# A change to a kernel

A Trainium2 kernel in raw Bass. Each change is traced through the code before it is run; then its result is given, and at the end why.

## The inputs

From the reference program:

~~~python
kernel_name = 'mk_metaformer_d1_conv_nchw1024_r4_504821'
~~~

The reference program's inputs, by name, type and shape:

~~~text
x: float32 [8, 256, 16, 16]
L0_conv_w1: float32 [8, 8]
L0_conv_b1: float32 [8]
L0_conv_gn_gamma: float32 [8]
L0_conv_gn_beta: float32 [8]
L0_conv_w_dw: float32 [8, 1, 3, 3]
L0_conv_b_dw: float32 [8]
L0_conv_w_pw: float32 [8, 8]
L0_conv_b_pw: float32 [8]
L0_conv_w_fp: float32 [8, 8]
L0_conv_b_fp: float32 [8]
L0_ffn_Wg: float32 [256, 8]
L0_ffn_W1: float32 [8, 256, 1024]
L0_ffn_b1: float32 [8, 1024]
L0_ffn_W2: float32 [8, 1024, 256]
L0_ffn_b2: float32 [8, 256]
~~~

## The kernel

This version passes the check below. Parts that the changes do not touch are left out, as marked.

~~~python
from contextlib import ExitStack
import numpy as np
import concourse.bass as bass
from concourse import mybir
ALU = mybir.AluOpType
ACT = mybir.ActivationFunctionType
AX_X = mybir.AxisListType.X
F32 = mybir.dt.float32
F16 = mybir.dt.float16
I32 = mybir.dt.int32
U32 = mybir.dt.uint32
U8 = mybir.dt.uint8
P = 128
B, C, H, W = 8, 256, 16, 16
PX = H * W
NTOK = B * PX
NBLK = NTOK // P
CG = 8
HALVES = C // P
NT = B * HALVES
PAD = H + 2
KW = W // 2 + 1
NF = H * KW
NMIX = 2 * NF + H + W
TAPS = 3
E, F, TOP_K = 8, 1024, 2
DC, FC = C // P, F // P
SLOTS_MOST = NTOK * TOP_K
TILES = SLOTS_MOST // P + E - 1
TCOL = TILES + 1
TROWS = NTOK + P
EPS_C, EPS_G = 1e-6, 1e-5
XS, WS, HS, GS = 64.0, 256.0, 16.0, 16384.0
LOW = -3e38
PIECE = DC * F
EXPERT = 4 * PIECE
EARLY = 4
FIRST = SLOTS_MOST // P // E
QUARTERS = 4
NQ = E * QUARTERS
QF = F * DC // 2
NSTG = 4
QUARTERS_FIRST = QUARTERS
QUARTERS_AHEAD = QUARTERS + 1
UNROLL = 4
LEAD = 3
NBIAS = 4
LATE_ROWS = B - 2
MULTIPLES = 1.5 * P * 2 ** 23
DVE_GATES = 12
POOL_PADS = 6
TINY = 1e-30
def _columns(widths):
    at, out = 0, {}
    for name, n in widths:
        out[name] = slice(at, at + n)
        at += n
    return out, at
CONST, NCONST = _columns([("ident", P), ("blocks", P), ("resize", H), ("own", CG),
                          ("tiles", TCOL), ("before", E * E), ("steps", NBLK), ("token", NBLK), ("rev", E),
                          ("spare", 1), ("minusrow", 1), ("spread", P), ("dft", DC * NMIX)])
C16, NC16 = _columns([("ident", P), ("earlier", P), ("ones", P), ("bias", P), ("iota", P), ("tiles", TCOL)])
PAR, NPAR = _columns([("w1", CG), ("wpw", CG), ("wdw", 9), ("b1", 1), ("gamma", 1), ("beta", 1),
                      ("bdw", 1), ("bpw", 1), ("bfp", 1), ("betarow", CG), ("wfp", CG * CG),
                      ("bpwrow", P), ("wg", HALVES * E), ("b1e", E * FC)])
def build(nc, x_tok, const, const16, params, w1, w2, b2, out):
    with ExitStack() as ctx:
        def sb(name, shape, dt=F32):
            return ctx.enter_context(nc.sbuf_tensor(name, shape, dt))
        def sem(name):
            return ctx.enter_context(nc.semaphore(name))
        xn_rows = nc.dram_tensor("xn_rows", [TROWS, 2 * C], F16, kind="Internal").ap()
# ... lines 73 to 90 left out
        cst = sb("cst", [P, NCONST])
        c16 = sb("c16", [P, NC16], F16)
        par = sb("par", [P, NPAR])
        b2t = sb("b2t", [P, NBIAS, C])
        b1t = sb("b1t", [P, NBIAS, FC])
        perm = sb("perm", [P, E], U32)
        def view(at, n, dt=F32):
            v = fb[:, at:at + n]
            return v if dt is F32 else v.bitcast(dt)
# ... lines 100 to 106 left out
        def place(n, at, size):
            return wt[:, n * EXPERT + at:n * EXPERT + at + size]
# ... lines 109 to 152 left out
        fm = sb("fm", [P, NT, H])
        tmv = sb("tmv", [P, NBLK, 2])
        trs = sb("trs", [P, NBLK])
        trs64 = sb("trs64", [P, NBLK])
        lg = sb("lg", [P, NBLK, E])
# ... lines 158 to 174 left out
        ps = ctx.enter_context(nc.psum_tensor("ps", [P, 8, 512], F32))
        QB, WB = [6, 7], [0, 1]
        xT_ps = ps[:, 0, 0:256].bitcast(F16)
        def h_ps(s):
            return ps[:, 1 + 2 * s:3 + 2 * s, :].rearrange("p b n -> p (b n)")
        def y_ps(s):
            return ps[:, 5 + s, :]
# ... lines 182 to 211 left out
        gate_mm = sem("gate_mm")
        gate_sig = sem("gate_sig")
        gate_row = sem("gate_row")
        gated_done = sem("gated_done")
        gate_col = sem("gate_col")
        small_ready = sem("small_ready")
        small_mm = sem("small_mm")
        exp_in = sem("exp_in")
        exp_done = sem("exp_done")
        tapw_done = sem("tapw_done")
        coef_done = sem("coef_done")
        taps_mm = sem("taps_mm")
        shift_done = sem("shift_done")
        map_done = sem("map_done")
        sig_done = sem("sig_done")
        z_done = sem("z_done")
        zt_done = sem("zt_done")
        t_done = sem("t_done")
        xn_done = sem("xn_done")
        trs_done = sem("trs_done")
        tables_set = sem("tables_set")
        xhi_done = sem("xhi_done")
        xlo_done = sem("xlo_done")
        logit_mm = sem("logit_mm")
        logit_done = sem("logit_done")
        sigl_done = sem("sigl_done")
        sel_done = sem("sel_done")
        prefix_mm = sem("prefix_mm")
        pay_done = sem("pay_done")
        hot_done = sem("hot_done")
        table_mm = sem("table_mm")
        table_done = sem("table_done")
        spare_zero = sem("spare_zero")
        g_in = [sem(f"g_in{i}") for i in range(UNROLL)]
        add_out = sem("add_out")
        xT_mm = sem("xT_mm")
        xT_done = sem("xT_done")
        l1_mm = sem("l1_mm")
        gelu_done = sem("gelu_done")
        hhi_done = sem("hhi_done")
        h_done = sem("h_done")
        ylo_done = sem("ylo_done")
        l2_mm = sem("l2_mm")
        y_done = sem("y_done")
        def quarter(h, part):
            at, q = h // QUARTERS * EXPERT, h % QUARTERS
            if q < DC:
                return wt[:, at + part * PIECE + q * F:at + part * PIECE + (q + 1) * F]
            at += 2 * PIECE + (q - DC) * 2 * QF
            return wt[:, at:at + 2 * QF].rearrange("p (f v d) -> p f v d", v=2, d=C)[:, :, part, :]
        def quarters_at(n):
            first = QUARTERS_FIRST if n == 0 else n + QUARTERS_AHEAD
            return range(first, min(n + QUARTERS_AHEAD + 1, NQ))
        def slot_of(u):
            return u if u < 4 else u % 2
        def staged(h):
            piece = stg[:, h % NSTG, :]
            return piece if h % QUARTERS < DC else piece.rearrange("p (f d) -> p f d", d=C)
        w1_dram = w1.rearrange("e (c p) f -> e p c f", p=P)
        w2_dram = w2.rearrange("e (c p) d -> e p c d", p=P)
        out_rows = out[0:NTOK, :].rearrange("(k p) c -> p k c", p=P)
        xn_dram = xn_rows[0:NTOK, :].rearrange("(k p) c -> p k c", p=P)
        x_dram = x_tok.rearrange("(k p) c -> p k c", p=P)
        col = lambda name, k=0: par[:, PAR[name].start + k:PAR[name].start + k + 1]
        cc = lambda name: cst[:, CONST[name]]
        inner = lambda t0, n: xln_pad[:, t0:t0 + n, 1:1 + H, 1:1 + W]
        block = ctx.enter_context(nc.Block())
        @block.sync
        def _(sp):
            sp.dma_start(x_t := xt[:, 0:4, :], x_dram[:, 0:4, :]).then_inc(x_in[0], 16)
            sp.dma_start(par[:, :], params).then_inc(const_in, 16)
            sp.dma_start(cst[:, :], const).then_inc(const_in, 16)
            sp.dma_start(c16[:, :], const16).then_inc(const_in, 16)
            for q in range(1, 4):
                sp.dma_start(xt[:, 4 * q:4 * q + 4, :], x_dram[:, 4 * q:4 * q + 4, :]).then_inc(x_in[q], 16)
            sp.wait_ge(spare_zero, 1)
            sp.dma_start(xn_rows[NTOK:TROWS, :], zrow).then_inc(spare_set, 16)
            sp.dma_start(out[NTOK:TROWS, :], zrow.bitcast(F32)).then_inc(spare_set, 16)
            place, expert = sp.alloc_register("place"), sp.alloc_register("expert")
            def load(h):
                if h % QUARTERS == 0:
                    sp.reg_load(expert, perm[0:1, h // QUARTERS:h // QUARTERS + 1].bitcast(I32))
                e = sp.snap(expert, min_val=0, max_val=E - 1)
                if h >= NSTG:
                    sp.wait_ge(lo_done, h - NSTG + 1)
                q = h % QUARTERS
                if q < DC:
                    src = w1_dram[bass.ds(e, 1), :, q, :].rearrange("e p f -> (e p) f")
                else:
                    n = FC // 2
                    src = w2_dram[bass.ds(e, 1), :, (q - DC) * n:(q - DC + 1) * n, :].rearrange("e p c d -> (e p) c d")
                sp.dma_start(staged(h), src).then_inc(stg_in[h % NSTG], 16)
            tile_place, tile_expert = sp.alloc_register("tile_place"), sp.alloc_register("tile_expert")
            def biases(i):
                sp.reg_load(tile_place, texp[0:1, i:i + 1])
                at = sp.snap(tile_place, min_val=0, max_val=E - 1)
                sp.reg_load(tile_expert, perm[0:1, bass.ds(at, 1)].bitcast(I32))
                e = sp.snap(tile_expert, min_val=0, max_val=E - 1)
                if i >= NBIAS:
                    sp.wait_ge(y_done, i - NBIAS + 1)
                sp.dma_start(b1t[:, i % NBIAS, :], params[:, bass.ds(e * FC + PAR["b1e"].start, FC)])\
                    .then_inc(bias_in[i % NBIAS], 16)
                sp.dma_start(b2t[:, i % NBIAS, :], b2[0:1, bass.ds(e * C, C)].broadcast_to([P, C]))\
                    .then_inc(bias_in[i % NBIAS], 16)
            def rows_out(b):
                sp.wait_ge(xhi_done, 2 * b + 2)
                sp.wait_ge(xlo_done, 2 * b + 2)
                sp.dma_start(xn_dram[:, 2 * b:2 * b + 2, :], xrow[:, 2 * b:2 * b + 2, :]).then_inc(xn_out, 16)
            for b in range(B):
                sp.wait_ge(t_done, b + 1)
                sp.dma_start(out_rows[:, 2 * b:2 * b + 2, :], xt[:, 2 * b:2 * b + 2, :]).then_inc(t_out, 16)
            for b in range(B - NSTG + 1):
                rows_out(b)
            sp.wait_ge(perm_done, 1)
            for h in range(NSTG):
                load(h)
                if h + 1 < NSTG:
                    rows_out(B - NSTG + 1 + h)
            sp.wait_ge(table_done, 2)
            for i in range(NBIAS):
                biases(i)
            for h in range(NSTG, quarters_at(0)[-1] + NSTG + 1):
                load(h)
            for n in range(1, TILES):
                if n + NBIAS - 1 < TILES:
                    biases(n + NBIAS - 1)
                for h in quarters_at(n):
                    if h + NSTG < NQ:
                        load(h + NSTG)
            sp.wait_ge(add_out, 16 * TILES)
        @block.gpsimd
        def _(pool):
            nc.gpsimd.memset(late[:, NBLK * C:NBLK * C + NT * PAD * PAD], 0.0).then_inc(pad_zero, 1)
            nc.gpsimd.memset(zrow, 0.0).then_inc(spare_zero, 1)
            nc.gpsimd.memset(fb[:, 1824:2848], 0.0)
            nc.gpsimd.memset(fb[:, 0:1024], 0.0).then_inc(pad_zero, 1)
            g = nc.gpsimd
            pool.wait_ge(pad_zero, 2)
            def rows_lo(b):
                for k in (2 * b, 2 * b + 1):
                    pool.wait_ge(xhi_done, k + 1)
                    g.tensor_tensor(out=xrow[:, k, C:2 * C], in0=xn[:, k, :], in1=xrow[:, k, 0:C],
                                    op=ALU.subtract).then_inc(xlo_done, 1)
            for b in range(POOL_PADS):
                pool.wait_ge(tr_copied, b + 1)
                g.tensor_copy(inner(2 * b, 2), xc[:, b % 2, :].rearrange("p (t h w) -> p t h w", t=2, w=W))\
                    .then_inc(padded, 1)
            g.tensor_scalar(by_row, c16[:, C16["iota"]].unsqueeze(2).broadcast_to([P, P, NBLK]), -1.0, 0.0,
                            ALU.mult, ALU.add).then_inc(tables_set, 1)
            for t in range(NT):
                pool.wait_ge(gate_sig, t // CG + 1)
                if t == 0:
                    pool.wait_ge(padded, POOL_PADS)
                    pool.wait_ge(tr_copied, B)
                g.tensor_tensor(
                    out=gated[:, t].rearrange("p (h w) -> p h w", w=W), in0=xln_pad[:, t, 1:1 + H, 1:1 + W],
                    in1=sg[:, t, 0:H].unsqueeze(2).broadcast_to([P, H, W]), op=ALU.mult).then_inc(gate_row, 1)
            for t in range(DVE_GATES, NT):
                pool.wait_ge(gate_row, t + 1)
                gv = gated[:, t].rearrange("p (h w) -> p h w", w=W)
                g.tensor_tensor(out=gv, in0=gv, in1=sg[:, t, H:H + W].unsqueeze(1).broadcast_to([P, H, W]),
                                op=ALU.mult).then_inc(gate_col, 1)
            for u in range(NT // 2):
                if u == 0:
                    pool.wait_ge(fm_done, 1)
                if u >= 2:
                    pool.wait_ge(map_done, u - 1)
                for s in range(2):
                    t = 2 * u + s
                    g.tensor_tensor(
                        out=rf[:, u % 2, s * PX:(s + 1) * PX].rearrange("p (i j) -> p i j", j=W),
                        in0=cc("resize").unsqueeze(2).broadcast_to([P, H, W]),
                        in1=fm[:, t, :].unsqueeze(1).broadcast_to([P, H, W]), op=ALU.mult).then_inc(rf_done, 1)
            for b in range(B):
                rows_lo(b)
            pool.wait_ge(table_done, 1)
            pool.wait_ge(spare_set, 32)
            pool.wait_ge(t_out, 16 * B)
            pool.wait_ge(xn_out, 16 * B)
            def gather(i):
                g = i % UNROLL
                if i >= UNROLL:
                    pool.wait_ge(xT_mm, i - (UNROLL - 1))
                nc.gpsimd.indirect_dma_start(
                    out=xg[:, g, :], out_offset=None, in_=xn_rows,
                    in_offset=bass.IndirectOffsetOnAxis(ap=idx[:, i:i + 1].bitcast(U32), axis=0),
                ).then_inc(g_in[g], 16)
            def add(i):
                if i > 0:
                    pool.wait_ge(add_out, 16 * i)
                pool.wait_ge(y_done, i + 1)
                nc.gpsimd.indirect_dma_start(
                    out=out, out_offset=bass.IndirectOffsetOnAxis(ap=idx[:, i:i + 1].bitcast(U32), axis=0),
                    in_=yb[:, i % 2, :], in_offset=None, compute_op=ALU.add).then_inc(add_out, 16)
            for i in range(LEAD):
                gather(i)
            for i in range(TILES + LEAD):
                if i >= LEAD:
                    add(i - LEAD)
                if i + LEAD < TILES:
                    gather(i + LEAD)
        @block.scalar
        def _(act):
            def split_hi(h):
                act.wait_ge(stg_in[h % NSTG], 16 * (h // NSTG + 1))
                nc.scalar.activation(quarter(h, 0), staged(h), ACT.Copy, scale=WS).then_inc(hi_done, 1)
            def deviation(dst, var, eps, done):
                nc.scalar.activation(dst, var, ACT.Sqrt, bias=eps[:, 0:1]).then_inc(done, 1)
            act.wait_ge(eps_set, 1)
            for b in range(2):
                act.wait_ge(var_c, b + 1)
                deviation(dev[:, 2 * b:2 * b + 2], mv[:, 2 * b:2 * b + 2, 1], eps_c, dev_c)
            act.wait_ge(exp_in, 1)
            nc.scalar.activation(prow[:, 2 * CG:3 * CG], prow[:, CG:2 * CG], ACT.Exp).then_inc(exp_done, 1)
            for b in range(B):
                if b + 2 < B:
                    act.wait_ge(var_c, b + 3)
                    deviation(dev[:, 2 * b + 4:2 * b + 6], mv[:, 2 * b + 4:2 * b + 6, 1], eps_c, dev_c)
                act.wait_ge(tr_done, b + 1)
                if b >= 2:
                    act.wait_ge(padded, b - 1)
                if b >= POOL_PADS:
                    nc.scalar.activation(inner(2 * b, 2), ps[:, b % 2, :].rearrange("p (t h w) -> p t h w", t=2, w=W),
                                         ACT.Copy)
                nc.scalar.activation(xc[:, b % 2, :], ps[:, b % 2, :], ACT.Copy).then_inc(tr_copied, 1)
                for t in (2 * b, 2 * b + 1):
                    act.wait_ge(dft_done, t + 1)
                    if t >= 2:
                        act.wait_ge(mag_done, t - 1)
                    nc.scalar.activation(rc[:, t, :], ps[:, 2 + t % 2, 2 * NF:NMIX], ACT.Copy)
                    nc.scalar.activation(sq[:, t % 2, :], ps[:, 2 + t % 2, 0:2 * NF], ACT.Square).then_inc(sq_done, 1)
            def shift(u):
                act.wait_ge(taps_mm, u + 1)
                if u >= 4:
                    act.wait_ge(map_done, u - 3 if u < 6 else u - 1)
                for r in range(TAPS):
                    q = slice(32 * r, 32 * r + 32)
                    src, dst, n = max(r - 1, 0), max(1 - r, 0), H - abs(r - 1)
                    a = nc.scalar.activation(
                        shifted[slot_of(u)][q, :].rearrange("p (t h w) -> p t h w", t=2, w=W)[:, :, dst:dst + n, :],
                        ps[q, QB[u % 2], :].rearrange("p (t h w) -> p t h w", t=2, w=W)[:, :, src:src + n, :],
                        ACT.Copy)
                a.then_inc(shift_done, 1)
            act.wait_ge(gate_mm, 1)
            for g in range(2):
                n = NT // 2
                nc.scalar.activation(sg[:, g * n:(g + 1) * n, :],
                                     ps[:, 4, g * 256:(g + 1) * 256].rearrange("p (t n) -> p t n", t=n),
                                     ACT.Sigmoid, bias=col("b1"), scale=1.0 / H).then_inc(gate_sig, 1)
            shift(0)
            act.wait_ge(exp_in, 2)
            nc.scalar.activation(s2r[:, 1, :], s2r[:, 0, :], ACT.Exp).then_inc(exp_done, 1)
            shift(1)
            shift(2)
            act.wait_ge(mag_done, NT)
            nc.scalar.activation(mag, mag, ACT.Sqrt).then_inc(root_done, 1)
            shift(3)
            act.wait_ge(var_g, 1)
            deviation(grs[:, :], gmv[:, :, 1], eps_g, dev_g)
            def sigmoids(u):
                act.wait_ge(map_done, u + 1)
                for t in (2 * u, 2 * u + 1):
                    if t == 0:
                        act.wait_ge(coef_done, 5)
                    if t >= 2:
                        act.wait_ge(z_done, t - 1)
                    nc.scalar.activation(sig[:, t % 2, :], ps[:, WB[u % 2], (t % 2) * PX:(t % 2 + 1) * PX],
                                         ACT.Sigmoid, bias=bias[:, t:t + 1]).then_inc(sig_done, 1)
            def rows_hi(b):
                act.wait_ge(trs_done, 1 if b < LATE_ROWS else 2)
                for k in (2 * b, 2 * b + 1):
                    nc.scalar.activation(xn[:, k, :], xt[:, k, :], ACT.Identity, bias=shift64[:, k:k + 1],
                                         scale=trs64[:, k:k + 1]).then_inc(xn_done, 1)
                for k in (2 * b, 2 * b + 1):
                    act.wait_ge(xn_done, k + 1)
                    nc.scalar.activation(xrow[:, k, 0:C], xn[:, k, :], ACT.Copy).then_inc(xhi_done, 1)
            def deviations(b, n):
                act.wait_ge(var_t, b + n)
                deviation(trs[:, 2 * b:2 * (b + n)], tmv[:, 2 * b:2 * (b + n), 1], eps_g, dev_t)
            for u in range(B):
                sigmoids(u)
                if u in (0, 1, 4, 5):
                    shift(u + 4 if u < 2 else u + 2)
            deviations(0, LATE_ROWS)
            for b in range(LATE_ROWS - 1):
                rows_hi(b)
            deviations(LATE_ROWS, B - LATE_ROWS)
            for b in range(LATE_ROWS - 1, B):
                rows_hi(b)
            act.wait_ge(logit_done, 2)
            nc.scalar.activation(sgl[:, :, :], lg[:, :, :], ACT.Sigmoid).then_inc(sigl_done, 1)
            for h in range(QUARTERS_FIRST):
                split_hi(h)
            nc.scalar.activation(scrap[:, :], eps_c, ACT.Gelu_apprx_tanh)
            for n in range(TILES):
                s = n % 2
                if n == 0:
                    act.wait_ge(table_mm, 2)
                for h in quarters_at(n):
                    split_hi(h)
                act.wait_ge(bias_in[n % NBIAS], 32 * (n // NBIAS + 1))
                act.wait_ge(l1_mm, n + 1)
                if n >= 2:
                    act.wait_ge(h_done, n - 1)
                for f in range(FC):
                    a = nc.scalar.activation(hid[:, s, f * P:(f + 1) * P], h_ps(s)[:, f * P:(f + 1) * P],
                                             ACT.Gelu_apprx_tanh, bias=b1t[:, n % NBIAS, f:f + 1],
                                             scale=1.0 / (XS * WS))
                a.then_inc(gelu_done, 1)
        @block.tensor
        def _(pe):
            ident = cc("ident")
            dft = cc("dft").rearrange("p (c n) -> p c n", c=DC)
            pe.wait_ge(const_in, 48)
            pe.wait_ge(small_ready, 1)
            for a in range(HALVES):
                m = pe.matmul(ps[:, 5, 0:E], w1d[:, :], par[:, PAR["wg"].start + a * E:PAR["wg"].start + (a + 1) * E],
                              start=(a == 0), stop=(a == HALVES - 1))
            m.then_inc(small_mm, 1)
            def x_logits(b):
                if b == 0:
                    pe.wait_ge(small_ready, 2)
                pe.wait_ge(tr_copied, b + 1)
                for k in range(2):
                    o = (2 * b + k) * E
                    for a in range(HALVES):
                        m = pe.matmul(ps[:, 7, o:o + E], xc[:, b % 2, a * PX + k * P:a * PX + (k + 1) * P],
                                      wgc[:, a, :], start=(b == 0 and k == 0 and a == 0), stop=(a == HALVES - 1),
                                      skip_group_check=True)
                if b == B - 1:
                    m.then_inc(x_logit_mm, 1)
            for b in range(B):
                pe.wait_ge(ln_done, b + 1)
                if b >= 2:
                    pe.wait_ge(tr_copied, b - 1)
                for a in range(HALVES):
                    for k in range(2):
                        m = pe.transpose(ps[:, b % 2, (2 * a + k) * P:(2 * a + k + 1) * P],
                                         xln_tok[:, 2 * b + k, a * P:(a + 1) * P], ident)
                m.then_inc(tr_done, 1)
                for a in range(HALVES):
                    t = 2 * b + a
                    if t >= 2:
                        pe.wait_ge(sq_done, t - 1)
                    for k in range(2):
                        m = pe.matmul(ps[:, 2 + t % 2, 0:NMIX], xln_tok[:, 2 * b + k, a * P:(a + 1) * P],
                                      dft[:, k, :], start=(k == 0), stop=(k == 1))
                    m.then_inc(dft_done, 1)
                if b > 0:
                    x_logits(b - 1)
            x_logits(B - 1)
            pe.wait_ge(sq_done, NT)
            pe.matmul(ps[:, 4, :], w1d[:, :], rc[:, :, :].rearrange("p t n -> p (t n)"),
                      start=True, stop=True).then_inc(gate_mm, 1)
            pe.wait_ge(tapw_done, 1)
            pe.wait_ge(padded, POOL_PADS)
            pe.wait_ge(tr_copied, B)
            def taps(u):
                if u >= 2:
                    pe.wait_ge(shift_done, u - 1)
                for k in range(TAPS):
                    m = pe.matmul(ps[0:96, QB[u % 2], :], tapw[:, k, :],
                                  xln_pad[:, 2 * u:2 * u + 2, 1:1 + H, k:k + W],
                                  start=(k == 0), stop=(k == TAPS - 1))
                m.then_inc(taps_mm, 1)
            def rest(u):
                if u >= 2:
                    pe.wait_ge(sig_done, 2 * u - 2)
                pe.wait_ge(shift_done, u + 1)
                pe.matmul(ps[:, WB[u % 2], :], cst[0:96, CONST["spread"]], shifted[slot_of(u)][0:96, :],
                          start=True, stop=False)
                for t in (2 * u, 2 * u + 1):
                    pe.wait_ge(coef_done, t + 1 if t < 4 else t + 2)
                    pe.matmul(ps[:, WB[u % 2], (t % 2) * PX:(t % 2 + 1) * PX], coefw[:, t % 4, :], gated[:, t, :],
                              start=False, stop=False)
                pe.wait_ge(rf_done, 2 * u + 2)
                pe.matmul(ps[:, WB[u % 2], :], wfpd[:, :], rf[:, u % 2, :], start=False, stop=True)\
                    .then_inc(map_done, 1)
            taps(0)
            pe.wait_ge(small_ready, 3)
            pe.matmul(ps[0:NT, 5, 128:256], dwm[:, :], wpwd[:, :], start=True, stop=False)
            pe.matmul(ps[0:NT, 5, 128:256], ones_row[0:1, 0:NT],
                      par[0:1, PAR["bpwrow"]], start=False, stop=True).then_inc(small_mm, 1)
            for u in range(1, 4):
                taps(u)
            pe.wait_ge(small_ready, 4)
            pe.transpose(ps[:, 5, 256:256 + NT], s2r[:, 2, :], ident[0:NT, 0:NT]).then_inc(small_mm, 1)
            taps(4)
            pe.wait_ge(small_ready, 5)
            pe.matmul(ps[:, 5, 288:288 + NT], cc("blocks"), bterm[:, :], start=True, stop=True).then_inc(small_mm, 1)
            taps(5)
            def back(b):
                if b == 0:
                    pe.wait_ge(gate_sig, 2)
                if b >= 2:
                    pe.wait_ge(t_done, b - 1)
                pe.wait_ge(z_done, 2 * b + 2)
                for k in range(2):
                    for a in range(HALVES):
                        m = pe.transpose(ps[:, 2 + b % 2, (2 * k + a) * P:(2 * k + a + 1) * P],
                                         z[:, 2 * b + a, k * P:(k + 1) * P], ident)
                m.then_inc(zt_done, 1)
                for k in range(2):
                    o = (2 * b + k) * E
                    for a in range(HALVES):
                        m = pe.matmul(ps[:, 4, o:o + E], z[:, 2 * b + a, k * P:(k + 1) * P], wgc[:, a, :],
                                      start=(b == 0 and k == 0 and a == 0), stop=(a == HALVES - 1), skip_group_check=True)
                if b == B - 1:
                    m.then_inc(logit_mm, 1)
            for u in range(NT // 2):
                rest(u)
                if 1 <= u < 3:
                    taps(u + 5)
                if u >= 2:
                    back(u - 2)
            for b in range(B - 2, B):
                back(b)
            pe.wait_ge(sel_done, 1)
            ones16, before16 = c16[:, C16["ones"]], c16[:, C16["earlier"]]
            selv = sel16[:, :, :].rearrange("p k e -> p (k e)")
            pre = ps[:, 5, 0:(NBLK + 1) * E].rearrange("p (k e) -> p k e", e=E)
            pe.matmul(pre[:, 0:NBLK, :], before16, sel16[:, :, :], start=True, stop=False, skip_group_check=True)
            for k in range(NBLK):
                n = NBLK - k
                m = pe.matmul(pre[:, k + 1:NBLK + 1, :], ones16,
                              sel16[:, k:k + 1, :].broadcast_to([P, n, E]), start=False, stop=(k == NBLK - 1),
                              skip_group_check=True)
            m.then_inc(prefix_mm, 1)
            def table(v, bank):
                for k in range(2 * NBLK):
                    if k % NBLK == 0:
                        pe.wait_ge(hot_done, k // NBLK + 1 if v == 0 else 3)
                    m = pe.matmul(ps[:, bank, 0:2 * TCOL], hot[:, k // NBLK, :, k % NBLK], pay[:, v:v + 2, :, k],
                                  start=(k == 0), stop=(k == 2 * NBLK - 1))
                m.then_inc(table_mm, 1)
            table(0, 7)
            pe.wait_ge(table_done, 2)
            ident16 = c16[:, C16["ident"]]
            def turn(n):
                g = n % UNROLL
                pe.wait_ge(g_in[g], 16 * (n // UNROLL) + 16)
                for c in range(4):
                    m = pe.transpose(xT_ps[:, c * P:(c + 1) * P], xg[:, g, c * P:(c + 1) * P], ident16)
                m.then_inc(xT_mm, 1)
            expert = [pe.alloc_register(f"expert{n}") for n in range(UNROLL)]
            def load_expert(n):
                pe.reg_load(expert[n % UNROLL], texp[0:1, n:n + 1])
            def piece(e, at, n):
                return wbytes[:, bass.ds(e * (2 * EXPERT) + 2 * at, 2 * n)].bitcast(F16)
            def step(n):
                s = n % 2
                one, two = n < TILES, n >= 2
                if n % FIRST == 0 and n < FIRST * E:
                    pe.wait_ge(lo_done, QUARTERS * (n // FIRST + 1))
                if one:
                    e1 = pe.snap(expert[n % UNROLL], min_val=0, max_val=E - 1)
                if two:
                    e2 = pe.snap(expert[(n - 2) % UNROLL], min_val=0, max_val=E - 1)
                if n < 2:
                    pe.wait_ge(xT_done, n + 1)
                else:
                    pe.wait_ge(h_done, n - 1)
                for f in range(FC):
                    for c in range(DC if one else 0):
                        pe.lower_ap(piece(e1, c * F + f * P + P - 1, 1))
                        pe.lower_ap(piece(e1, PIECE + c * F + f * P + P - 1, 1))
                    if two:
                        pe.lower_ap(piece(e2, 2 * PIECE + f * 2 * C, 2 * C))
                    for c in range(DC if one else 0):
                        dst = h_ps(s)[:, f * P:(f + 1) * P]
                        hi = piece(e1, c * F + f * P, P)
                        lo = piece(e1, PIECE + c * F + f * P, P)
                        pe.matmul(dst, hi, xT[:, s, c * P:(c + 1) * P], start=(c == 0 and f % 4 == 0), stop=False,
                                  skip_group_check=True)
                        pe.matmul(dst, hi, xT[:, s, (2 + c) * P:(3 + c) * P], start=False, stop=False,
                                  skip_group_check=True)
                        m = pe.matmul(dst, lo, xT[:, s, c * P:(c + 1) * P], start=False, stop=(c == DC - 1),
                                      skip_group_check=True)
                        if (f, c) == (FC - 1, DC - 1):
                            m.then_inc(l1_mm, 1)
                    if two:
                        w = piece(e2, 2 * PIECE + f * 2 * C, 2 * C)
                        hi = piece(e2, 2 * PIECE + f * 2 * C, C)
                        pe.matmul(y_ps(s), hhi[:, s, f * P:(f + 1) * P], w, start=(f == 0), stop=False)
                        m = pe.matmul(y_ps(s)[:, 0:C], hlo[:, s, f * P:(f + 1) * P], hi, start=False,
                                      stop=(f == FC - 1))
                        if f == FC - 1:
                            m.then_inc(l2_mm, 1)
                    if f == 1 and n + 1 < TILES:
                        turn(n + 1)
                    if f == FC // 2 and n + 1 < TILES:
                        load_expert(n + 1)
            turn(0)
            load_expert(0)
            table(2, 6)
            for n in range(TILES + 2):
                step(n)
        @block.vector
        def _(dve):
            v = nc.vector
            steps = [0]
            def link(ins):
                steps[0] += 1
                ins.then_inc(dve_step, 1)
                dve.wait_ge(dve_step, steps[0])
            def split_lo(h):
                dve.wait_ge(hi_done, h + 1)
                v.scalar_tensor_tensor(out=quarter(h, 1), in0=staged(h), scalar=WS, in1=quarter(h, 0),
                                       op0=ALU.mult, op1=ALU.subtract).then_inc(lo_done, 1)
            def diag(dst, row):
                return v.tensor_tensor(out=dst.rearrange("p (g c) -> p g c", c=CG),
                                       in0=cc("blocks").rearrange("p (g c) -> p g c", c=CG),
                                       in1=row.unsqueeze(1).broadcast_to([P, P // CG, CG]), op=ALU.mult)
            v.memset(eps_c, EPS_C)
            v.memset(eps_g, EPS_G).then_inc(eps_set, 1)
            v.memset(ones_row[:, :], 1.0)
            v.memset(w1d[:, :], 1.0 / C).then_inc(small_ready, 1)
            def stats_c(b):
                if b % 2 == 0:
                    dve.wait_ge(x_in[b // 2], 16)
                for k in (2 * b, 2 * b + 1):
                    ins = v.bn_stats(bn6[:, k, :], xt[:, k, :])
                link(ins)
                for k in (2 * b, 2 * b + 1):
                    ins = v.bn_aggr(mv[:, k, :], bn6[:, k, :])
                ins.then_inc(var_c, 1)
            def norm_c(b):
                dve.wait_ge(dev_c, b + 1)
                link(v.reciprocal(rstd[:, 2 * b:2 * b + 2], dev[:, 2 * b:2 * b + 2]))
                for k in (2 * b, 2 * b + 1):
                    ins = v.tensor_scalar(xln_tok[:, k, :], xt[:, k, :], mv[:, k, 0:1], rstd[:, k:k + 1],
                                          ALU.subtract, ALU.mult)
                ins.then_inc(ln_done, 1)
            def power(t):
                dve.wait_ge(sq_done, t + 1)
                if t == 0:
                    dve.wait_ge(spare_set, 32)
                v.scalar_tensor_tensor(out=mag[:, t, :], in0=sq[:, t % 2, 0:NF], scalar=TINY, in1=sq[:, t % 2, NF:2 * NF],
                                       op0=ALU.max, op1=ALU.add).then_inc(mag_done, 1)
            for b in range(2):
                stats_c(b)
            norm_c(0)
            stats_c(2)
            norm_c(1)
            dve.wait_ge(const_in, 48)
            key, key_top = tot[:, 0:E], tot[:, E:2 * E]
            s1row, e1, m1 = prow[:, 0:CG], prow[:, 2 * CG:3 * CG], pcol[:, 0:1]
            link(v.tensor_reduce(out=m1, in_=par[:, PAR["betarow"]], axis=AX_X, op=ALU.max))
            v.tensor_scalar(prow[:, CG:2 * CG], par[:, PAR["betarow"]], m1, None, ALU.subtract).then_inc(exp_in, 1)
            dve.wait_ge(exp_done, 1)
            link(v.tensor_reduce(out=pcol[:, 1:2], in_=e1, axis=AX_X, op=ALU.add))
            link(v.reciprocal(pcol[:, 2:3], pcol[:, 1:2]))
            link(v.tensor_scalar(s1row, e1, pcol[:, 2:3], None, ALU.mult))
            v.tensor_tensor(out=prow[:, 3 * CG:4 * CG], in0=s1row, in1=par[:, PAR["wpw"]], op=ALU.mult)
            link(v.tensor_tensor(out=prow[:, 4 * CG:5 * CG], in0=s1row, in1=cc("own"), op=ALU.mult))
            vcol, s1col = pcol[:, 3:4], pcol[:, 4:5]
            v.tensor_reduce(out=vcol, in_=prow[:, 3 * CG:4 * CG], axis=AX_X, op=ALU.add)
            link(v.tensor_reduce(out=s1col, in_=prow[:, 4 * CG:5 * CG], axis=AX_X, op=ALU.add))
            v.tensor_scalar(pcol[:, 5:14], par[:, PAR["wdw"]], vcol, None, ALU.mult)
            link(v.tensor_scalar(pcol[:, 14:15], vcol, col("bdw"), None, ALU.mult))
            v.scalar_tensor_tensor(out=pcol[:, 15:16], in0=s1col, scalar=col("bpw"), in1=pcol[:, 14:15],
                                   op0=ALU.mult, op1=ALU.add)
            v.memset(tapw, 0.0).then_inc(dve_step, 1)
            steps[0] += 1
            dve.wait_ge(dve_step, steps[0])
            group = cc("blocks")[:, 0:P:CG]
            for k in range(TAPS * TAPS):
                ins = v.tensor_scalar(tapw[:, k % TAPS, k // TAPS * 32:k // TAPS * 32 + P // CG], group,
                                      pcol[:, 5 + k:6 + k], None, ALU.mult)
            ins.then_inc(tapw_done, 1)
            dve.wait_ge(small_mm, 1)
            for a in range(HALVES):
                v.tensor_tensor(out=wgc[:, a, :], in0=par[:, PAR["wg"].start + a * E:PAR["wg"].start + (a + 1) * E],
                                in1=ps[:, 5, 0:E], op=ALU.subtract)
            diag(w1d[:, :], par[:, PAR["w1"]]).then_inc(small_ready, 1)
            diag(wpwd[:, :], par[:, PAR["wpw"]])
            v.tensor_copy(tok16[:, :, :], cc("token").unsqueeze(1).broadcast_to([P, TOP_K, NBLK]))
            v.tensor_scalar(by_tile, c16[:, C16["tiles"]].unsqueeze(2).broadcast_to([P, TCOL, 2 * NBLK]), float(P), None,
                            ALU.mult)
            link(v.tensor_reduce(out=prow[:, 5 * CG:6 * CG], in_=par[:, PAR["wfp"]].rearrange("p (o c) -> p o c", c=CG),
                                 axis=AX_X, op=ALU.add))
            diag(wfpd[:, :], prow[:, 5 * CG:6 * CG])
            for b in range(2, B):
                if b + 1 < B:
                    stats_c(b + 1)
                norm_c(b)
                power(2 * (b - 2))
                power(2 * (b - 2) + 1)
            for b in (B - 2, B - 1):
                power(2 * b)
                power(2 * b + 1)
            dve.wait_ge(x_logit_mm, 1)
            v.tensor_tensor(out=xlg[:, :, :], in0=ps[:, 7, 0:NBLK * E].rearrange("p (k e) -> p k e", e=E),
                            in1=dev[:, :].unsqueeze(2).broadcast_to([P, NBLK, E]), op=ALU.mult)
            dve.wait_ge(padded, POOL_PADS)
            dve.wait_ge(tr_copied, B)
            link(v.tensor_reduce(out=tot[:, :], in_=rc[:, :, 0:H], axis=AX_X, op=ALU.add))
            v.tensor_copy(r3[:, :, 1:2], tot[:, :].unsqueeze(2))
            v.tensor_tensor(out=r3[:, :, 0:1], in0=tot[:, :].unsqueeze(2), in1=rc[:, :, H - 1:H], op=ALU.subtract)
            v.tensor_tensor(out=r3[:, :, 2:3], in0=tot[:, :].unsqueeze(2), in1=rc[:, :, 0:1], op=ALU.subtract)
            for n, c in ((0, W - 1), (1, 0)):
                v.tensor_copy(q3[:, :, 1, n:n + 1], rc[:, :, H + c:H + c + 1])
                for d, r in ((0, H - 1), (2, 0)):
                    ins = v.tensor_tensor(out=q3[:, :, d, n:n + 1], in0=rc[:, :, H + c:H + c + 1],
                                          in1=xln_pad[:, :, 1 + r, 1 + c:2 + c], op=ALU.subtract)
            link(ins)
            v.tensor_copy(s9[:, :, :, 1], r3[:, :, :])
            v.tensor_tensor(out=s9[:, :, :, 0], in0=r3[:, :, :], in1=q3[:, :, :, 0], op=ALU.subtract)
            link(v.tensor_tensor(out=s9[:, :, :, 2], in0=r3[:, :, :], in1=q3[:, :, :, 1], op=ALU.subtract))
            s9v = s9[:, :, :, :].rearrange("p t a b -> p t (a b)")
            link(v.tensor_tensor(out=s9v, in0=s9v, in1=par[:, PAR["wdw"]].unsqueeze(1).broadcast_to([P, NT, 9]),
                                 op=ALU.mult))
            link(v.tensor_reduce(out=dwm[:, :], in_=s9v, axis=AX_X, op=ALU.add))
            v.tensor_scalar(dwm[:, :], dwm[:, :], 1.0 / PX, col("bdw"), ALU.mult, ALU.add).then_inc(small_ready, 1)
            def gate(t):
                dve.wait_ge(gate_row, t + 1)
                gv = gated[:, t].rearrange("p (h w) -> p h w", w=W)
                v.tensor_tensor(out=gv, in0=gv, in1=sg[:, t, H:H + W].unsqueeze(1).broadcast_to([P, H, W]),
                                op=ALU.mult).then_inc(gated_done, 1)
# ... lines 831 to 865 left out
            def weigh(t):
                if t >= 4:
                    dve.wait_ge(map_done, t // 2 - 1)
                v.tensor_scalar(coefw[:, t % 4, :], cc("blocks"), coef[:, t:t + 1], None, ALU.mult).then_inc(coef_done, 1)
# ... lines 870 to 877 left out
            def apply_gate(t):
                dve.wait_ge(sig_done, t + 1)
                v.tensor_tensor(out=z[:, t, :].rearrange("p (h w) -> p h w", w=W), in0=inner(t, 1)[:, 0],
                                in1=sig[:, t % 2, :].rearrange("p (h w) -> p h w", w=W), op=ALU.mult).then_inc(z_done, 1)
            def add_x(b):
                dve.wait_ge(zt_done, b + 1)
                v.tensor_tensor(out=xt[:, 2 * b:2 * b + 2, :], in0=ps[:, 2 + b % 2, :].rearrange("p (k c) -> p k c", c=C),
                                in1=xt[:, 2 * b:2 * b + 2, :], op=ALU.add).then_inc(t_done, 1)
            def stats_t(b):
                dve.wait_ge(t_done, b + 1)
                for k in (2 * b, 2 * b + 1):
                    ins = v.bn_stats(bn6[:, k, :], xt[:, k, :])
                link(ins)
                for k in (2 * b, 2 * b + 1):
                    ins = v.bn_aggr(tmv[:, k, :], bn6[:, k, :])
                ins.then_inc(var_t, 1)
            def invert(b, n):
                dve.wait_ge(dev_t, 1 if b == 0 else 2)
                at = slice(2 * b, 2 * (b + n))
                link(v.reciprocal(trs[:, at], trs[:, at]))
                link(v.tensor_scalar(trs64[:, at], trs[:, at], XS, None, ALU.mult))
                v.scalar_tensor_tensor(out=shift64[:, at], in0=tmv[:, at, 0], scalar=-1.0, in1=trs64[:, at],
                                       op0=ALU.mult, op1=ALU.mult).then_inc(trs_done, 1)
            for b in range(B + 2):
# ... lines 902 to 951 left out
            def choose(dst, src):
                link(v.tensor_tensor(out=picked, in0=pick, in1=src.unsqueeze(1).broadcast_to([P, TOP_K, NBLK, E]),
                                     op=ALU.mult))
                link(v.tensor_reduce(out=dst, in_=picked, axis=AX_X, op=ALU.add))
# ... lines 956 to 980 left out
            v.tensor_scalar(texp[:, :], texpc[:, :], float(E - 1), None, ALU.min).then_inc(table_done, 1)
            v.tensor_tensor(out=lg[:, :, :], in0=lg[:, :, :], in1=trs[:, :].unsqueeze(2).broadcast_to([P, NBLK, E]),
                            op=ALU.mult).then_inc(logit_done, 1)
            for h in range(QUARTERS_FIRST):
# ... lines 985 to 993 left out
            def rows_T(n):
                s = n % 2
                dve.wait_ge(xT_mm, n + 1)
                if n >= 2:
                    dve.wait_ge(l1_mm, n - 1)
                v.tensor_copy(xT[:, s, :], xT_ps).then_inc(xT_done, 1)
            def halves(n):
                s = n % 2
                dve.wait_ge(gelu_done, n + 1)
                if n >= 2:
                    dve.wait_ge(l2_mm, n - 1)
                v.tensor_scalar(hhi[:, s, :], hid[:, s, :], HS, None, ALU.mult).then_inc(hhi_done, 1)
                dve.wait_ge(hhi_done, n + 1)
                v.scalar_tensor_tensor(out=hlo[:, s, :], in0=hid[:, s, :], scalar=HS, in1=hhi[:, s, :],
                                       op0=ALU.mult, op1=ALU.subtract).then_inc(h_done, 1)
            def scaled(n):
                s = n % 2
                dve.wait_ge(l2_mm, n + 1)
                dve.wait_ge(bias_in[n % NBIAS], 32 * (n // NBIAS + 1))
                if n >= 2:
                    dve.wait_ge(add_out, 16 * n - 16)
                v.scalar_tensor_tensor(out=yb[:, s, :], in0=b2t[:, n % NBIAS, :], scalar=WS * HS, in1=y_ps(s)[:, C:2 * C],
                                       op0=ALU.mult, op1=ALU.add).then_inc(ylo_done, 1)
                dve.wait_ge(ylo_done, n + 1)
                v.tensor_tensor_reduce(out=yb[:, s, :], in0=y_ps(s)[:, 0:C], in1=yb[:, s, :], scale=gates[:, n:n + 1],
                                       scalar=0.0, op0=ALU.add, op1=ALU.add, accum_out=s2c[:, 0:1]).then_inc(y_done, 1)
# ... lines 1020 to 1034 left out
def _constants():
# ... lines 1036 to 1063 left out
    h = np.zeros((P, NC16), np.float16)
    h[:, C16["ident"]] = np.eye(P)
    h[:, C16["earlier"]] = p[:, None] < p[None, :]
    h[:, C16["ones"]] = 1
    h[[0, 32], C16["bias"]] = HS
    h[:, C16["iota"]] = p[None, :]
    h[:, C16["tiles"]] = np.arange(TCOL)
    return c, h
def kernel(**inputs):
# ... lines 1073 to 1079 left out
    par[:, PAR["w1"]] = np.tile(g["w1"].T, (n, 1))
    par[:, PAR["wpw"]] = np.tile(g["w_pw"].T, (n, 1))
    par[:, PAR["wdw"]] = np.tile(g["w_dw"].reshape(CG, 9), (n, 1))
    for name, key in (("b1", "b1"), ("gamma", "gn_gamma"), ("beta", "gn_beta"), ("bdw", "b_dw"), ("bpw", "b_pw"), ("bfp", "b_fp")):
        par[:, PAR[name]] = np.tile(g[key][:, None], (n, 1))
    par[:, PAR["betarow"]] = g["gn_beta"][None, :]
    par[:, PAR["wfp"]] = g["w_fp"].reshape(1, -1)
    par[:, PAR["bpwrow"]] = np.tile(g["b_pw"], n)[None, :]
# ... lines 1088 to 1098 left out
    aps = [nc.dram_tensor(k, v.shape, mybir.dt.from_np(v.dtype), kind="ExternalInput").ap() for k, v in arrays.items()]
    out = nc.dram_tensor("out", (TROWS, C), F32, kind="ExternalOutput").ap()
# ... lines 1101 to 1105 left out
~~~

## The check

Each version is built for the chip and then run in the instruction-level simulator with its race detector on. The run must end, and the outputs must be finite and agree with the reference within bounds. A version can fail by a data race, a semaphore race, a deadlock, NaN or inf, wrong values, a read of memory that it has not written, or a refusal by the build. The simulator fills memory that was never written with NaN and refuses most reads of bytes that still belong to an earlier tile. The race detector takes semaphore waits and drains, with what follows from them, as order. Queue order serves between TensorE's matmuls and transposes, except in the row-tile case below; on another engine it does not order a compute instruction's write after an earlier compute instruction's read, whatever the distance. It also counts as data races, when nothing orders them, two engines on one PSUM bank and 32-partition quadrant, reads included; two matmuls from different row tiles of one tiling mode into one bank and quadrant; and two Pool instructions in which different Q7 cores both read or both write the same 16 partitions, the cores being counted from each operand's start partition. A wait on an engine's compute instruction covers its earlier compute instructions. Most reads of SBUF or PSUM bytes last written under another tensor's name are refused, padding included.

## Change 1, to the kernel above

~~~diff
--- before.py
+++ after.py
@@ -384,6 +384,7 @@
                         in1=fm[:, t, :].unsqueeze(1).broadcast_to([P, H, W]), op=ALU.mult).then_inc(rf_done, 1)
             for b in range(B):
                 rows_lo(b)
+            g.tensor_tensor(out=trs[:, :], in0=trs[:, :], in1=tmv[:, :, 1], op=ALU.pow)
             pool.wait_ge(table_done, 1)
             pool.wait_ge(spare_set, 32)
             pool.wait_ge(t_out, 16 * B)
~~~

### Trace

1. The diff has one hunk, on the Pool queue. After the loop `for b in range(B): rows_lo(b)` and before `pool.wait_ge(table_done, 1)` it adds `g.tensor_tensor(out=trs[:, :], in0=trs[:, :], in1=tmv[:, :, 1], op=ALU.pow)`. It reads and rewrites `trs` ([128, 16], fp32) and reads column 1 of `tmv` ([128, 16, 2]). It takes no PSUM, increments no semaphore and has no wait of its own.

2. Shapes and memory. NBLK = 2048 / 128 = 16, so output, first input and second input are all [128, 16]; `tmv[:, :, 1]` steps 2 fp32 along the partition. All are SBUF, so the rule that GpSimd cannot touch PSUM does not bite. Is `pow` allowed in a Pool `tensor_tensor`? The Trainium skill does not say, and no printed line refuses it. Some risk of a refusal stays, without evidence for it. No space changes.

3. Are the bytes written before the Pool reads them? `trs` is written by ACT in `deviations(b, n)` (Sqrt into `trs[:, 2*b:2*(b+n)]`, raising `dev_t`), then by DVE in `invert`: `link(v.reciprocal(trs[:, at], trs[:, at]))`. With LATE_ROWS = 6, the parts are blocks 0 to 11 and 12 to 15. `invert` ends with `trs_done`, one per part. On ACT, `rows_hi(b)` waits for `trs_done` 1 for b < 6 and 2 for b = 6, 7. The Pool's last `rows_lo(7)` waits `xhi_done` for k = 14 and 15, so 15 and then 16. Those increments follow ACT's wait on `trs_done` 2, so every reciprocal is behind the Pool. `tmv` is written by `bn_aggr` with `var_t`; ACT's `deviations` waits on it, and so it too is earlier. The reads are covered.

4. Earlier readers of `trs`: `link(v.tensor_scalar(trs64[:, at], trs[:, at], XS, ...))` is on DVE before `trs_done`, and its `link` waits for completion. This write-after-read is ordered through the same chain. ACT's `rows_hi` reads `trs64` and `shift64`, not `trs`. Nothing wrong here.

5. Neighbours on Pool: the preceding instruction is `rows_lo(7)`, k = 15, which writes `xrow` and reads `xn`. No buffer is shared with `trs` or `tmv`, and every operand covers all 128 partitions from partition 0, so each Q7 core stays on its own 16 partitions. The next Pool instructions are waits and gathers over `idx`, `xn_rows` and `xg`. No conflict.

6. Later readers of `trs`: DVE has, straight after the `texp` instruction that raises `table_done`, `v.tensor_tensor(out=lg[:, :, :], in0=lg[:, :, :], in1=trs[:, :].unsqueeze(2)...)`, raising `logit_done`. Is that read ordered before the Pool's write? The Pool would have to wait on `logit_done` or something later. Before the added line its last waits are `xhi_done` 15 and 16, raised by ACT in `rows_hi`, and ACT reaches `act.wait_ge(logit_done, 2)` only after all of `rows_hi`. So those waits say nothing of the `lg` multiply. `pool.wait_ge(table_done, 1)` stands after the added line and so does not hold it back.

7. Is the Pool's write ordered before that read instead? The write carries no increment. A wait on a later Pool compute instruction would cover it. None follows: the next Pool increments are `g_in`, from gathers issued after `table_done` 1; PE waits for them in `turn(0)`, which comes after `pe.wait_ge(table_done, 2)`, and DVE meets the effect only through `xT_mm` in `rows_T`, after the multiply. The lines of DVE at 902 to 951 and 956 to 980 are left out; an earlier wait there on `xlo_done` would cover only `rows_lo`, which precedes the added write. So neither direction has an edge: a Pool write and a DVE read of the same 16 fp32 per partition are unordered.

8. Value effect: where the write lands first, `lg` is scaled by (1/std) raised to the variance rather than 1/std. The selection key is not seen to use it, but the sigmoid of `lg` feeds the gates. If the write lands after the read, the result would be unharmed. Values depend on the schedule, while the missing order does not.

9. Weighing: the shapes, the written bytes and the earlier readers close. The open access is the Pool's in-place write of `trs` against DVE's `lg` multiply, with no semaphore path in either direction. A race detector that takes only waits and drains as order would report it, ahead of any comparison of outputs. A refusal of `pow` by the build is the smaller alternative. The forecast is a data race.

Verdict before the run: it fails with a data race (chance of passing: 4 in 100).

### Result

The version failed with a data race.

~~~text
RaceCondition: Single-core race (core 0)
WRITE(trs) without proper synchronization with prior op READ(trs) which is DVE instruction #297, but this WRITE is only synchronized with DVE instructions through #290.
Prior Instruction I-9629 : DVE TensorTensor out=[dt.float32@lg_set:[[128, 128], [1, 128]]] in=[dt.float32@lg_set:[[128, 128], [1, 128]], dt.float32@trs_set:[[16, 128], [1, 16], [0, 8]]] op=AluOpType.mult  update:S[logit_done]++1
Current Instruction I-1407 :  PL TensorTensor out=[dt.float32@trs_set:[[16, 128], [1, 16]]] in=[dt.float32@trs_set:[[16, 128], [1, 16]], dt.float32@tmv_set+1:[[32, 128], [2, 16]]] op=AluOpType.pow 
~~~

## Trying a fix

Steps 6 and 7 found it. I-1407 is the added Pool `pow` writing `trs`; I-9629, DVE #297, is the `lg` multiply raising `logit_done`. Pool is ordered only through #290. It needs that increment before writing, hence `logit_done` 2, the count ACT uses.

~~~diff
--- before.py
+++ after.py
@@ -385,4 +385,5 @@
             for b in range(B):
                 rows_lo(b)
+            pool.wait_ge(logit_done, 2)
             g.tensor_tensor(out=trs[:, :], in0=trs[:, :], in1=tmv[:, :, 1], op=ALU.pow)
             pool.wait_ge(table_done, 1)
~~~

The wait puts the `lg` multiply before the `pow`, so the multiply keeps the unchanged `trs`. The risk is a deadlock, since all gathers now follow `logit_done` 2. In the printed code PE's `table(0, 7)` precedes `turn(0)`, so the tables need no gather. The left-out lines likely raise `logit_done` first and hold no later read of `trs`. These risks look small. Chance of passing: 92 in 100.

The patched version passed the check.

The run confirms that the wait on `logit_done` orders the multiply before the `pow`, without deadlock; the patched version was not run on a chip. The fault is cured and the change kept. The gathers now queue behind the wait as well. "the tables need no gather" is false for `table(2, 6)`, which follows `turn(0)`. The forecast guessed at left-out lines.

## Why change 1 failed

Semaphore waits are what order engines: the Trainium skill's architecture page calls unsynced concurrent access to the same memory a real hazard, and the check's text counts between these two engines only waits and drains. Before the change the multiply was the last printed user of `trs`, and no printed write followed it. A chip can be harmed: if the write lands first, the logits are scaled by a changed `trs` before the sigmoid (not run).

The trace in hindsight. Steps 6 and 7 decided it, and they hold: the message confirms the missing edge from the reader to the write, and the patched version passed once that edge was supplied. One detail of step 7 is too narrow: DVE does not meet the Pool's later instructions only through `xT_mm` in `rows_T`, since `scaled` also waits on `add_out`. That wait too stands after the multiply, so the finding is unchanged.

The recount holds: NBLK is 16, LATE_ROWS is 6, and `xhi_done` ends at 16.

Steps 6 and 7 lean partly on lines left out of DVE; the message settles the reader's side.

Step 2's doubt about `pow` on Pool is settled for the build and the simulator, since the patched version still holds the instruction and passed. The values that it leaves in `trs` are not shown, as no printed line reads them afterwards, and the instruction was not run on a chip. Step 8's wrong logits were not run.

To carry over. When an instruction that rewrites a shared buffer is added to one engine's queue, list every reader and writer of that buffer on the other engines and, off TensorE, on its own, and check that each access is ordered against the new write: a wait (on its own engine also an explicit drain) standing before the write covers it, directly or through a chain, or the access itself waits for the write. A read that must see the old value needs the first. A wait that the writing engine makes after the write does not hold the write back.
